# A change to a kernel

A Trainium2 kernel in Tile. Each change is traced through the code before it is run; then its result is given, and at the end why.

## The inputs

From the reference program:

~~~python
kernel_name = 'mk_conv_preact_d4_conv_nhwc96_2ac7f2'
~~~

The reference program's inputs, by name, type and shape:

~~~text
x: float32 [8, 64, 64, 96]
L0_conv_in_proj_w: float32 [384, 96]
L0_conv_conv_w: float32 [192, 1, 3, 3]
L0_conv_conv_b: float32 [192]
L0_conv_x_proj_weight: float32 [4, 38, 192]
L0_conv_dt_projs_weight: float32 [4, 192, 6]
L0_conv_dt_projs_bias: float32 [4, 192]
L0_conv_A_logs: float32 [768, 16]
L0_conv_Ds: float32 [768]
L0_conv_ln_gamma: float32 [192]
L0_conv_ln_beta: float32 [192]
L0_conv_out_proj_w: float32 [96, 192]
L1_conv_in_proj_w: float32 [384, 96]
L1_conv_conv_w: float32 [192, 1, 3, 3]
L1_conv_conv_b: float32 [192]
L1_conv_x_proj_w: float32 [4, 38, 192]
L1_conv_A_logs: float32 [4, 6]
L1_conv_Ds: float32 [4, 6, 32]
L1_conv_dt_bias: float32 [4, 6]
L1_conv_ln_w: float32 [192]
L1_conv_ln_b: float32 [192]
L1_conv_out_proj_w: float32 [96, 192]
L2_conv_in_proj_w: float32 [384, 96]
L2_conv_conv_w: float32 [192, 1, 3, 3]
L2_conv_conv_b: float32 [192]
L2_conv_x_proj_weight: float32 [4, 38, 192]
L2_conv_dt_projs_weight: float32 [4, 192, 6]
L2_conv_dt_projs_bias: float32 [4, 192]
L2_conv_A_logs: float32 [768, 16]
L2_conv_Ds: float32 [768]
L2_conv_out_norm_w: float32 [192]
L2_conv_out_norm_b: float32 [192]
L2_conv_out_proj_w: float32 [96, 192]
L3_conv_W1: float32 [384, 96]
L3_conv_b1: float32 [384]
L3_conv_W2: float32 [96, 384]
L3_conv_b2: float32 [96]
L3_conv_coef: float32 [384, 3]
~~~

## The kernel

This version passes the check below. Parts that the changes do not touch are left out, as marked.

~~~python
from contextlib import ExitStack
import numpy as np
import concourse.bass as bass
import concourse.tile as tile
from concourse import mybir
from concourse._compat import with_exitstack
F32 = mybir.dt.float32
AF = mybir.ActivationFunctionType
ALU = mybir.AluOpType
PSUM = bass.MemoryType.PSUM
DRAM = bass.MemoryType.DRAM
H = W = 64
L = H * W
DM = 96
NST = 16
RK = 6
XR = RK + 2 * NST
K = 4
LC = 512
NCH = L // LC
SEG = LC + 1
NCG = 6
NSG = 4
Q = 128
NQ = L // Q
HID = 384
C_IN = 0
C_XP = C_IN + 384
C_OUT = C_XP + K * 2 * XR
C_CW = C_OUT + 192
C_CB = C_CW + 18
C_D = C_CB + 2
C_G = C_D + 8
C_B = C_G + 2
C_DTB = C_B + 2
C_ALL = C_DTB + 8
LWC = 6 * RK + 2
K_SEL = 0
K_RED = K_SEL + 128
K_ID = K_RED + 32
K_GRP = K_ID + 128
K_TF = K_GRP + 96
K_TB = K_TF + 128
K_UF = K_TB + 128
K_UB = K_UF + 128
K_LW = K_UB + 128
K_DIA = K_LW + 2 * LWC
K_S6 = K_DIA + 6
K_BLK = K_S6 + 4 * 96
K_UP = K_BLK + 192
K_DN = K_UP + 128
K_ALL = K_DN + 64
# ... lines 53 to 72 left out
):
    nc = tc.nc
    batch = x.shape[0]
    wp = ctx.enter_context(tc.tile_pool(name="weights", bufs=1))
    def resident(name, src, shape):
        t = wp.tile(shape, F32, name=name)
        nc.sync.dma_start(t, src)
        return t
# ... lines 81 to 91 left out
    ident = cst[:, K_ID : K_ID + 128]
    group = cst[:DM, K_GRP : K_GRP + 96]
    zero = wp.tile([128, NSG], F32, name="zero")
    nc.vector.memset(zero, 0.0)
    eps = wp.tile([128, 1], F32, name="eps")
    nc.vector.memset(eps, 1e-5)
    avg = wp.tile([DM, DM], F32, name="avg")
    nc.vector.memset(avg, 1.0 / 192)
    row = wp.tile([128, DM], F32, name="row")
# ... lines 101 to 104 left out
    def skip_sum(name, w):
        d = wp.tile([DM, 2], F32, name=name)
        nc.vector.tensor_add(d, w[:, C_D : C_D + 2], w[:, C_D + 2 : C_D + 4])
        nc.vector.tensor_add(d, d, w[:, C_D + 4 : C_D + 6])
        nc.vector.tensor_add(d, d, w[:, C_D + 6 : C_D + 8])
        return d
# ... lines 111 to 114 left out
    lin = wp.tile([128, 3], F32, name="lin")
    nc.vector.tensor_mul(lin, coef[:, :, 2], b1)
    nc.vector.tensor_add(lin, lin, coef[:, :, 1])
    b2 = wp.tile([128, DM], F32, name="b2")
    wdp = ctx.enter_context(tc.tile_pool(name="delta_weights", bufs=1, space=DRAM))
    with (
        tc.tile_pool(name="setup", bufs=2) as sp,
        tc.tile_pool(name="setup_ps", bufs=1, space=PSUM) as pp,
    ):
        wdts = []
        for i, (dtw, dtx, w) in enumerate(((dt0, dx0, w0s), (dt2, dx2, w2s))):
            left = sp.tile([RK, K * 192], F32, name="left")
            nc.sync.dma_start(left, dtx)
            right = sp.tile([RK, K * 192], F32, name="right")
            nc.sync.dma_start(right, dtw)
            wdt = sp.tile([DM, K, 2, 224], F32, name="wdt")
# ... lines 131 to 135 left out
            for k in range(K):
                pw = pp.tile([DM, 2, 192], F32, name="pw", bufs=2)
                for hf in range(2):
                    nc.tensor.matmul(
                        pw[:, hf, :],
                        left[:, k * 192 + hf * 96 : k * 192 + hf * 96 + 96],
                        right[:, k * 192 : k * 192 + 192],
                        start=True,
                        stop=True,
                    )
                nc.vector.tensor_copy(wdt[:, k, :, :DM], pw[:, :, :DM])
                nc.vector.tensor_copy(wdt[:, k, :, 128:], pw[:, :, DM:])
            wdts.append(wdp.tile([DM, K, 2, 224], F32, name=f"wdt{i}"))
            nc.sync.dma_start(wdts[i], wdt)
        ones = sp.tile([128, 128], F32, name="ones", bufs=1)
        nc.vector.memset(ones, 1.0)
        b3s = sp.tile([128, DM], F32, name="b3s", bufs=1)
        nc.sync.dma_start(b3s, b3.partition_broadcast(128))
        pb = pp.tile([128, DM], F32, name="pb")
        for m in range(3):
            c0 = sp.tile([128, 128], F32, name="c0")
            nc.vector.tensor_scalar_mul(c0, ones, coef[:, m, 0:1])
            nc.tensor.matmul(pb, c0, w2t[:, m, :], start=(m == 0), stop=(m == 2))
        nc.vector.tensor_add(b2, pb, b3s)
    xp = ctx.enter_context(tc.tile_pool(name="residual", bufs=1, space=DRAM))
    sb3 = wp.tile([DM, 2], F32, name="sb3")
    def block(j):
        return slice(j * 512, (j + 1) * 512)
    def group_norm(sp, pp, stats, sb):
        mv = sp.tile([DM, 2], F32, name="mv")
        nc.vector.bn_aggr(mv, stats)
        pm = pp.tile([DM, 512], F32, name="pm", tag="gn")
        nc.tensor.matmul(pm[:, 0:1], group, mv[:, 0:1], start=True, stop=True)
        dev = sp.tile([DM, 1], F32, name="dev")
        nc.vector.tensor_copy(sb[:, 1:2], pm[:, 0:1])
# ... lines 171 to 173 left out
        pv = pp.tile([DM, 512], F32, name="pv", tag="gn")
        nc.tensor.matmul(pv[:, 0:1], group, dev, start=True, stop=True)
        nc.scalar.activation(dev, pv[:, 0:1], AF.Sqrt, bias=eps[:DM])
        nc.vector.reciprocal(sb[:, 0:1], dev)
# ... lines 178 to 180 left out
    def load(pool, xd):
        xs = pool.tile([DM, L], F32, name="xs", bufs=1)
        for j in range(4):
            s = slice(j * 1024, (j + 1) * 1024)
            nc.sync.dma_start(xs[:, s], xd[:, s])
        return xs
    def project(xs, sb, w, y):
        with (
            tc.tile_pool(name="front", bufs=3) as fp,
            tc.tile_pool(name="front_ps", bufs=4, space=PSUM) as pp,
        ):
            for j in range(8):
                xn = fp.tile([DM, 512], F32, name="xn")
                nc.gpsimd.tensor_scalar(
                    xn, xs[:, block(j)], sb[:, 0:1], sb[:, 1:2], ALU.mult, ALU.add
                )
                for hf in range(2):
                    pf = pp.tile([DM, 512], F32, name="pf")
                    nc.tensor.matmul(
                        pf, w[:, C_IN + hf * 96 : C_IN + hf * 96 + 96], xn, start=True, stop=True
                    )
                    nc.scalar.copy(y[:, hf, block(j)], pf)
    def taps(y, rows, hf, acc):
        at, end = rows
        av = acc.rearrange("p (r c) -> p r c", c=64)
        xv = y[:, hf, :].rearrange("p (r c) -> p r c", c=64)
        for tap in (4, 0, 1, 2, 3, 5, 6, 7, 8):
            dy, dx = tap // 3 - 1, tap % 3 - 1
            r0, r1 = max(at, -dy), min(end, 64 - dy)
            c0, c1 = max(0, -dx), min(64, 64 - dx)
            src = xv[:, r0 + dy : r1 + dy, c0 + dx : c1 + dx]
            yield tap, src, av[:, r0 - at : r1 - at, c0:c1]
    def conv(w, y, u, rows, hf):
        out = u[:, hf, rows[0] * 64 : rows[1] * 64]
        for tap, src, dst in taps(y, rows, hf, out):
            cw = w[:, C_CW + hf * 9 + tap : C_CW + hf * 9 + tap + 1]
            if tap == 4:
                nc.vector.tensor_scalar_mul(dst, src, cw)
            else:
                nc.vector.scalar_tensor_tensor(dst, src, cw, dst, ALU.mult, ALU.add)
        silu(w, u, rows, hf, out)
    def diagonals(dg, w):
        for n in range(18):
            nc.gpsimd.tensor_scalar_mul(
                dg[:, n, :], ident[:DM, :DM], w[:, C_CW + n : C_CW + n + 1]
            )
    def conv_pe(dg, y, j, hf, acc):
        for tap, src, dst in taps(y, (8 * j, 8 * j + 8), hf, acc):
            nc.tensor.matmul(dst, dg[:, 9 * hf + tap, :], src, start=(tap == 4), stop=(tap == 8))
    def silu(w, u, rows, hf, acc):
        nc.scalar.activation(
            u[:, hf, rows[0] * 64 : rows[1] * 64],
            acc,
            AF.Silu,
            bias=w[:, C_CB + hf : C_CB + hf + 1],
        )
    def back(xs, xd, w, sb, u, y, stats):
        with (
            tc.tile_pool(name="back", bufs=2) as bp,
            tc.tile_pool(name="back_ps", bufs=2, space=PSUM) as pp,
            tc.tile_pool(name="back_ps1", bufs=1, space=PSUM) as pp1,
            tc.manual_schedule(),
        ):
            live = {}
            def gate(j):
                xn = bp.tile([DM, 512], F32, name="xn")
                nc.gpsimd.tensor_scalar(
                    xn, xs[:, block(j)], sb[:, 0:1], sb[:, 1:2], ALU.mult, ALU.add
                )
                for hf in range(2):
                    pz = pp.tile([DM, 512], F32, name="pz")
                    nc.tensor.matmul(
                        pz,
                        w[:, C_IN + 192 + hf * 96 : C_IN + 288 + hf * 96],
                        xn,
                        start=True,
                        stop=True,
                    )
                    nc.scalar.activation(u[:, hf, block(j)], pz, AF.Silu)
            def centre(j):
                s = block(j)
                pm = pp.tile([DM, 512], F32, name="pm")
                for hf in range(2):
                    nc.tensor.matmul(pm, avg, y[:, hf, s], start=(hf == 0), stop=(hf == 1))
                nc.vector.tensor_sub(
                    y[:, :, s], y[:, :, s], pm.unsqueeze(1).to_broadcast([DM, 2, 512])
                )
                live["sq", j] = sq = bp.tile([DM, 2, 512], F32, name="sq", bufs=4)
                nc.scalar.activation(sq, y[:, :, s], AF.Square)
            def deviation(g):
                pv = pp1.tile([128, 512], F32, name="pv")
# ... lines 272 to 280 left out
                live["rs", g] = rs = bp.tile([128, 512], F32, name="rs")
                nc.scalar.activation(rs, pv, AF.Sqrt, bias=eps)
            def invert(g):
                nc.vector.reciprocal(live["rs", g], live["rs", g])
            def scale(j):
                s, at = block(j), slice(32 * (j % 4), 32 * (j % 4) + 1)
                pr = pp1.tile([DM, 512], F32, name="pr")
                nc.tensor.matmul(pr, row[at, :], live["rs", j // 4][at, :], start=True, stop=True)
                for hf in range(2):
                    nc.vector.scalar_tensor_tensor(
# ... lines 291 to 306 left out
            def finish(j):
                s = block(j)
                po = pp1.tile([DM, 512], F32, name="po")
# ... lines 310 to 330 left out
    def view(t, wh, at, n):
        if not wh:
            return t[:, at : at + n]
        return t.rearrange("p (h w) -> p w h", w=64)[:, at // 64 : (at + n) // 64, :]
    def cut(t, wh):
        return t.rearrange("p (w h) -> p w h", h=64) if wh else t
    def selective_scan(w, wdt, a, d, u, y):
        av4 = a.rearrange("p (k c g) -> p k c g", k=K, c=NCG)
        steps = [
            (k, c)
            for k in range(K)
            for c in (range(NCH) if k < 2 else range(NCH - 1, -1, -1))
        ]
        units = NCG
        weights = {}
        total = len(steps) * units
        with (
            tc.tile_pool(name="dram", bufs=2, space=DRAM) as dp,
            tc.tile_pool(name="chunk", bufs=2) as cp,
            tc.tile_pool(name="soft", bufs=1) as tp,
            tc.tile_pool(name="scan", bufs=3) as gp,
            tc.tile_pool(name="state", bufs=2) as stp,
            tc.tile_pool(name="p_misc", bufs=1, space=PSUM) as pmp,
            tc.tile_pool(name="p_y", bufs=1, space=PSUM) as pyp,
            tc.manual_schedule(),
        ):
            made = {}
            def prepare(i):
# ... lines 359 to 362 left out
                if i in (0, 2, NCH + 2, 2 * NCH + 2):
                    j = (i + NCH - 1) // NCH
                    weights[j] = cp.tile([DM, 2, 224], F32, name="wk")
                    nc.sync.dma_start(weights[j], wdt[:, j])
                pv = pyp.tile([128, LC], F32, name="pv", tag="py")
# ... lines 368 to 372 left out
                raw1 = tp.tile([128, LC], F32, name="raw1")
                nc.scalar.copy(raw1[:DM], pv[:DM])
                pv = pyp.tile([128, LC], F32, name="pv", tag="py")
                for hi in range(2):
# ... lines 377 to 380 left out
                raw0 = tp.tile([128, LC], F32, name="raw0")
                nc.scalar.copy(raw0, pv)
                bcd = dp.tile([32, LC], F32, name="bcd")
                nc.sync.dma_start(bcd, raw0[DM:])
                def copies(at, pool, name):
                    t = pool.tile([128, NSG, LC], F32, name=name)
                    src = bcd[at : at + NST].rearrange("(g n) l -> n g l", n=4)
                    for n in range(4):
                        nc.sync.dma_start(
                            t[32 * n : 32 * n + 32],
                            src[n : n + 1].to_broadcast([32, NSG, LC]),
                        )
                    return t
# ... lines 394 to 399 left out
                dd = dp.tile([192, LC], F32, name="dd")
                def repeat(hf):
                    dx = cp.tile([128, 3, LC], F32, name="dx")
                    src = dd[hf * 96 : hf * 96 + 96].rearrange("(q c) l -> c q l", c=32)
                    for n in range(4):
                        nc.sync.dma_start(dx[32 * n : 32 * n + 32], src)
                    m["dx"].append(dx)
# ... lines 407 to 412 left out
                du = tp.tile([DM, 2, LC], F32, name="du")
                for hf in range(2):
                    nc.gpsimd.tensor_mul(cut(du[:, hf, :], wh), cut(delta[hf], wh), uv[hf])
                m["du"] = du
                dud = dp.tile([32, 2, LC], F32, name="dud")
                nc.sync.dma_start(dud, du[64:96])
                m["du2"] = du2 = tp.tile([128, 2, LC], F32, name="du2")
# ... lines 420 to 423 left out
            def groups(t):
                return t[:, 1:].rearrange("p (g s) -> p g s", s=SEG)[:, :, :LC]
            def places(t, n, rev):
                return t[:, rev : n * SEG + rev].rearrange("p (g s) -> p g s", s=SEG)[
                    :, :, SEG - 1 if rev else 0
                ]
            def enter(t):
                i, n = t // units, t % units
                k, c = steps[i]
                first = c == (0 if k < 2 else NCH - 1)
                db = gp.tile([128, NSG * SEG + 1], F32, name="db")
                src = zero if first else states[i - 1][:, NSG * n : NSG * n + NSG]
                nc.scalar.copy(places(db, NSG, int(k >= 2)), src)
                made[i]["db", n] = db
            def spread(t):
                m, n = made[t // units], t % units
                rows = slice(32 * (n % 3), 32 * (n % 3) + 32)
                m["pu"] = pu = pmp.tile([128, LC], F32, name="pu", tag="misc")
                nc.tensor.matmul(pu, sel[rows, :], m["du"][rows, n // 3, :], start=True, stop=True)
            def with_b(t):
                m, n = made[t // units], t % units
                pool = n % 3 == 2
                (nc.gpsimd if pool else nc.vector).tensor_mul(
                    groups(m["db", n]),
                    (m["du2"][:, n // 3, :] if pool else m["pu"])
                    .unsqueeze(1)
                    .to_broadcast([128, NSG, LC]),
                    m["b"],
                )
            def decays(t, p):
                i, n = t // units, t % units
                k, _ = steps[i]
                dst = das[p][:, 1:].rearrange("p (g s) -> p g s", s=SEG)
                for g in range(2):
                    gs = 2 * p + g
                    nc.scalar.activation(
                        dst[:, g, :LC],
                        made[i]["dx"][n // 3][:, n % 3, :],
                        AF.Exp,
                        scale=av4[:, k, n, gs : gs + 1],
                    )
            def scan(t, p):
                i, n = t // units, t % units
                k, _ = steps[i]
                rev = int(k >= 2)
                way = slice(None, None, -1) if rev else slice(None)
                at = slice(2 * p * SEG + rev, 2 * (p + 1) * SEG + rev)
                if p == 0:
                    made[i]["h", n] = gp.tile([128, NSG * SEG + 1], F32, name="h", bufs=5)
# ... lines 473 to 480 left out
            def leave(t, more):
                i, n = t // units, t % units
                k, _ = steps[i]
                h = groups(made[i]["h", n])
                if n == 0:
                    states[i] = stp.tile([128, NCG * NSG], F32, name="state")
                nc.scalar.copy(
                    states[i][:, NSG * n : NSG * n + NSG], h[:, :, 0 if k >= 2 else LC - 1]
                )
                if more:
                    prepare_part(i + 1)
                nc.gpsimd.tensor_mul(h, h, made[i]["c"])
            def total_y(i, hf):
                k, c = steps[i]
                wh = k % 2 == 1
                py = pyp.tile([128, LC], F32, name="py", tag="py")[:DM]
                nc.tensor.matmul(
                    py,
                    skip[:, hf, :] if k == 0 else ident[:DM, :DM],
                    view((u if k == 0 else y)[:, hf, :], wh, c * LC, LC),
                    start=True,
                    stop=False,
                )
# ... lines 504 to 515 left out
            def prepare_part(i):
                if i < len(steps):
                    if i not in going:
                        going[i] = prepare(i)
                    next(going[i], None)
            dg = cp.tile([128, NSG, LC], F32, name="c").rearrange("p a b -> p (a b)")
            dg = dg[:DM, : 18 * DM].rearrange("p (n m) -> p n m", n=18)
            diagonals(dg, w)
            skip = tp.tile([DM, 2, DM], F32, name="skip")
            for hf in range(2):
                nc.gpsimd.tensor_scalar_mul(skip[:, hf, :], ident[:DM, :DM], d[:, hf : hf + 1])
            with tc.tile_pool(name="p_conv", bufs=2, space=PSUM) as pvp:
                def conv_block(n):
                    acc = pvp.tile([DM, 2, LC], F32, name="acc")
                    for hf in range(2):
                        conv_pe(dg, y, n, hf, acc[:, hf, :])
                    return n, acc
                def silu_block(n, acc):
                    for hf in range(2):
                        silu(w, u, (8 * n, 8 * n + 8), hf, acc[:, hf, :])
# ... lines 536 to 553 left out
            with tc.tile_pool(name="p_da", bufs=1, space=PSUM) as pap:
                das = [pap.tile([128, 2 * SEG + 1], F32, name=f"da{p}") for p in range(2)]
# ... lines 556 to 565 left out
                for t in range(total + 2):
# ... lines 567 to 584 left out
                    if n % 3 == 1 and t > 1:
                        nc.scalar.copy(*sums)
                    elif n == 0:
                        prepare_part(i + 1)
# ... lines 589 to 601 left out
    def chunked_scan(w, d, u, y):
        xproj = w[:, C_XP : C_XP + K * 2 * XR].rearrange("p (k j r) -> p k j r", k=K, j=2)
        yr = y.rearrange("p j (h w) -> p j w h", w=64)
        with tc.tile_pool(name="both", bufs=1) as bo, tc.tile_pool(name="bcd", bufs=1, space=DRAM) as bdp:
            cc = bo.tile([128, K_UP - K_TF], F32, name="cc")
            nc.sync.dma_start(cc, consts[:, K_TF:K_UP])
            lw_fixed = cc[:, K_LW - K_TF : K_DIA - K_TF].rearrange("p (i r) -> p i r", i=2)
            lw = bo.tile([128, 2, NQ, LWC], F32, name="lw")
            for i in range(2):
                (nc.gpsimd.tensor_copy if i else nc.vector.tensor_copy)(
                    lw[:, i, :, :], lw_fixed[:, i : i + 1, :].to_broadcast([128, NQ, LWC])
                )
            bts = [bo.tile([DM, 4 * Q], F32, name=f"bt{n}") for n in range(2)]
            for bt in bts:
                nc.gpsimd.memset(bt, 0.0)
            bcds = [bdp.tile([32, L], F32, name=f"bcd{k}") for k in range(K)]
            for o in range(2):
                with tc.tile_pool(name="order", bufs=1) as op:
                    chunked_order(o, w, d, xproj, u, y, yr, cc, lw, bts, bcds, op)
    def chunked_order(o, w, d, xproj, u, y, yr, cc, lw, bts, bcds, op):
        def part(at, n):
            return cc[:, at - K_TF : at - K_TF + n]
# ... lines 624 to 627 left out
        same = part(K_BLK, 192)[:DM]
        xt = op.tile([128, NQ, 192], F32, name="xt")
        xd = op.tile([128, NQ, 2, RK + NST], F32, name="xd")
        dt = op.tile([128, NQ, 2, RK], F32, name="dt")
        d_end = op.tile([128, NQ, 2, RK], F32, name="d_end")
        with (
            tc.tile_pool(name="turn", bufs=2) as cp,
            tc.tile_pool(name="pt", bufs=2, space=PSUM) as ptp,
            tc.tile_pool(name="px", bufs=1, space=PSUM) as pxp,
            tc.tile_pool(name="pc", bufs=1, space=PSUM) as pcp,
            tc.tile_pool(name="pr", bufs=2, space=PSUM) as prp,
            tc.tile_pool(name="acc", bufs=2, space=PSUM) as acp,
        ):
            if o == 0:
                dg = cp.tile([DM, 18, DM], F32, name="dg", bufs=1)
                diagonals(dg, w)
                for rows in ((0, 16), (16, 32), (32, 48), (48, 56)):
                    for hf in range(2):
                        conv(w, y, u, rows, hf)
                for hf in range(2):
                    acc = acp.tile([DM, 512], F32, name="acc")
                    conv_pe(dg, y, 7, hf, acc)
                    silu(w, u, (56, 64), hf, acc)
            for j in range(2):
                for i in range(2):
                    k = o + 2 * i
                    pr = prp.tile([128, 4 * Q], F32, name="pr")
# ... lines 655 to 663 left out
                    bcs = cp.tile([128, 4 * Q], F32, name="bcs")
# ... lines 665 to 670 left out
            for c in range(NQ):
                if o == 0:
                    uv = [u[:, hf, c * Q : (c + 1) * Q] for hf in range(2)]
                else:
                    uc = cp.tile([DM, 2, Q], F32, name="uc", bufs=4)
                    nc.gpsimd.tensor_copy(cut(uc[:, 0, :], True), view(u[:, 0, :], True, c * Q, Q))
                    nc.scalar.copy(cut(uc[:, 1, :], True), view(u[:, 1, :], True, c * Q, Q))
                    uv = [uc[:, hf, :] for hf in range(2)]
                pt = ptp.tile([128, 192], F32, name="pt")
                for hf in range(2):
                    nc.tensor.transpose(pt[:, hf * 96 : hf * 96 + 96], uv[hf], ident[:DM, :DM])
                (nc.vector.tensor_copy if c % 2 else nc.scalar.copy)(xt[:, c, :], pt)
                if c % 4 == 0:
                    px = pxp.tile([128, 4, 2, RK + NST], F32, name="px")
# ... lines 685 to 694 left out
            for i in range(2):
                k = o + 2 * i
                bias = r1s[:, k * RK : (k + 1) * RK]
                nc.vector.tensor_add(
                    dt[:, :, i, :],
                    xd[:, :, i, 0:RK],
                    bias.unsqueeze(1).to_broadcast([128, NQ, RK]),
                )
            nc.scalar.activation(dt, dt, AF.Softplus)
            for i in range(2):
# ... lines 705 to 707 left out
                nc.vector.tensor_mul(
                    dt_a, dt[:, :, i, :], a.unsqueeze(1).to_broadcast([128, NQ, RK])
                )
                pe = pcp.tile([128, NQ, RK], F32, name="pe")
                nc.tensor.matmul(pe, past[i], dt_a, start=True, stop=True)
                nc.scalar.activation(d_end[:, :, i, :], pe, AF.Exp)
            nc.vector.tensor_mul(d_end, d_end, dt)
        with (
            tc.tile_pool(name="quad", bufs=3) as qp,
            tc.tile_pool(name="chunk1", bufs=4) as cp,
            tc.tile_pool(name="state1", bufs=3) as stp,
            tc.tile_pool(name="p_quad", bufs=2, space=PSUM) as pqp,
            tc.tile_pool(name="p_seg", bufs=2, space=PSUM) as psg,
            tc.tile_pool(name="p_y", bufs=1, space=PSUM) as pyp,
            tc.tile_pool(name="p_st", bufs=1, space=PSUM) as pst,
            tc.manual_schedule(),
        ):
            quads = {}
            count = [0]
            def quad(i, base):
                m = quads[i, base] = {}
                here = slice(base * Q, (base + 4) * Q)
                src = bcds[o + 2 * i]
                bt = bts[count[0] % 2]
                count[0] += 1
                nc.sync.dma_start(bt[:NST], src[:NST, here])
                cr = qp.tile([DM, 4 * Q], F32, name="cr", bufs=2)
                for h in range(RK):
                    nc.sync.dma_start(cr[NST * h : NST * h + NST], src[NST:, here])
                pl = pqp.tile([128, 2, 256], F32, name="pl", tag="quad")
                for part, at in ((0, RK), (1, 0)):
                    for j in range(4):
                        nc.tensor.matmul(
                            pl[32 * j : 32 * j + 32, part, :Q],
                            lw[:, i, base + j, at : at + 32],
                            tris[i],
                            start=True,
                            stop=True,
                        )
                yield
                m["lr"] = lr = qp.tile([128, 2, Q], F32, name="lr", bufs=4)
                nc.scalar.copy(lr, pl[:, :, :Q])
                m["rr"] = rr = qp.tile([128, RK, Q], F32, name="rr")
                nc.gpsimd.tensor_mul(
                    rr,
                    lr[:, 1:2, :].to_broadcast([128, RK, Q]),
                    heads.unsqueeze(2).to_broadcast([128, RK, Q]),
                )
                yield
                pd = pqp.tile([128, 4, Q], F32, name="pd", tag="quad")
                for j in range(4):
                    nc.tensor.matmul(
                        pd[:DM, j, :], sel6[:, j, :], lr[:, 0, :], start=True, stop=True
                    )
                cb = pqp.tile([128, 4, Q], F32, name="cb", tag="quad")
                for j in range(4):
                    at = slice(j * Q, j * Q + Q)
                    nc.tensor.matmul(cb[:, j, :], bt[:, at], cr[:, at], start=True, stop=True)
                yield
                m["ec"] = ec = qp.tile([DM, 4, Q], F32, name="ec")
                nc.scalar.activation(ec, pd[:DM], AF.Exp)
                m["cbm"] = cbm = qp.tile([128, 4, Q], F32, name="cbm", bufs=4)
                nc.vector.tensor_mul(cbm, cb, tris[i].unsqueeze(1).to_broadcast([128, 4, Q]))
                m["ce"] = ce = qp.tile([DM, 4, Q], F32, name="ce", bufs=4)
                nc.gpsimd.tensor_mul(ce, ec, cr.rearrange("p (j t) -> p j t", j=4))
            items = []
            for n in range(NQ):
# ... lines 775 to 777 left out
            def by_head(v, n):
                return v.unsqueeze(2).to_broadcast([128, RK, n])
            def sums(n):
                for e in (n, n + 1):
                    i, c = items[e]
                    live[e] = it = {"sg": psg.tile([128, 2, 4, Q], F32, name="sg")}
                    if e + 2 < len(items):
                        it["bw"] = bw = cp.tile([128, RK, NST], F32, name="bw")
                        nc.gpsimd.tensor_mul(
                            bw,
                            xd[:, c, i, RK : RK + NST]
                            .unsqueeze(1)
                            .to_broadcast([128, RK, NST]),
                            by_head(d_end[:, c, i, :], NST),
                        )
                for p in range(2):
                    for e in (n, n + 1):
                        i, c = items[e]
                        m, j = quads[i, c - c % 4], c % 4
                        rows = slice(32 * j, 32 * j + 32)
                        nc.tensor.matmul(
                            live[e]["sg"][:, p, :3, :],
                            m["lr"][rows, 0, :],
                            m["rr"][rows, 3 * p : 3 * p + 3, :],
                            start=True,
                            stop=True,
                        )
            def decays(n):
                for e in (n, n + 1):
                    i, c = items[e]
                    it = live[e]
                    it["wt"] = wt = cp.tile([128, RK, Q], F32, name="wt")
# ... lines 810 to 814 left out
                    it["xdt"] = xdt = cp.tile([128, RK, 32], F32, name="xdt")
                    nc.gpsimd.tensor_mul(
                        xdt,
                        xt[:, c, :].rearrange("p (h d) -> p h d", h=RK),
                        by_head(dt[:, c, i, :], 32),
                    )
            def shares(n):
                if "bw" not in live[n]:
                    return
                st = pst.tile([DM, 2, 192], F32, name="st")
                for e in (n, n + 1):
# ... lines 826 to 828 left out
                    nc.tensor.matmul(
                        st[:, i, :],
                        it["bw"].rearrange("p h n -> p (h n)"),
                        xt[:, c, :],
                        start=True,
                        stop=True,
                    )
            def weights(n):
                for e in (n, n + 1):
                    i, c = items[e]
                    m, j, it = quads[i, c - c % 4], c % 4, live[e]
                    nc.vector.tensor_mul(
                        it["wt"],
                        it["wt"],
                        m["cbm"][:, j : j + 1, :].to_broadcast([128, RK, Q]),
                    )
            def advance(n):
                for e in (n, n + 1):
# ... lines 847 to 849 left out
                    if "st" in it:
                        new = stp.tile([DM, 192], F32, name=f"state{i}")
                        if states[i] is None:
                            nc.vector.tensor_mul(new, it["st"], same)
                        else:
                            own = stp.tile([DM, 192], F32, name="own", bufs=1)
                            nc.vector.tensor_mul(own, it["st"], same)
                            last = Q - 1 if i == 0 else 0
                            nc.vector.scalar_tensor_tensor(
                                new,
# ... lines 860 to 866 left out
            def outputs(n):
                py = pyp.tile([DM, 2, 2, Q], F32, name="py")
                for e in (n, n + 1):
# ... lines 870 to 872 left out
                    for hf in range(2):
                        for q in range(3):
                            h = 3 * hf + q
                            nc.tensor.matmul(
                                py[32 * q : 32 * q + 32, i, hf, :],
                                it["xdt"][:, h, :],
                                it["wt"][:, h, :],
                                start=True,
                                stop=it["before"] is None,
                            )
                        if it["before"] is not None:
                            nc.tensor.matmul(
# ... lines 885 to 887 left out
                                start=False,
                                stop=True,
                            )
            def add_y(n):
                for e in (n, n + 1):
                    i, c = items[e]
                    py = live.pop(e)["py"]
                    if o == 0 and e < NQ:
                        for hf in range(2):
                            at = slice(c * Q, c * Q + Q)
                            nc.vector.scalar_tensor_tensor(
                                y[:, hf, at],
# ... lines 900 to 906 left out
                    if o == 0:
                        yv = y[:, :, c * Q : c * Q + Q]
                    else:
                        yv = yr[:, :, 2 * c : 2 * c + 2, :]
                        py = py.rearrange("p j (w h) -> p j w h", h=64)
# ... lines 912 to 919 left out
                def at(f, t):
                    if 0 <= t < NQ:
                        f(2 * t)
# ... lines 923 to 929 left out
                    next(going[key], None)
                at(weights, n + 1)
                at(advance, n + 1)
                at(add_y, n)
    def spectral_layer(xd, sb, dst):
        with tc.tile_pool(name="spec", bufs=1) as lp, tc.tile_pool(name="spec2", bufs=2) as sp:
            xs = load(lp, xd)
            filters = lp.tile([128, 192], F32, name="filters")
            nc.sync.dma_start(filters, consts[:, K_UP:])
            up, down = filters[:64, :128], filters[:, 128:]
            xn = lp.tile([DM, L], F32, name="xn")
            xt = lp.tile([64, 64, DM], F32, name="xt", tag="turn")
            x1 = lp.tile([64, 128, DM], F32, name="x1")
            g = lp.tile([128, 128, DM], F32, name="g")
            with tc.tile_pool(name="ps0", bufs=4, space=PSUM) as pp:
                for j in range(8):
                    s = slice(j * 512, (j + 1) * 512)
                    nc.gpsimd.tensor_scalar(
                        xn[:, s], xs[:, s], sb[:, 0:1], sb[:, 1:2], ALU.mult, ALU.add
                    )
                for h0 in range(0, 64, 4):
                    pt = pp.tile([64, 4, DM], F32, name="pt", tag="t")
                    for i in range(4):
                        nc.tensor.transpose(
                            pt[:, i, :], xn[:, (h0 + i) * 64 : (h0 + i) * 64 + 64], ident[:DM, :DM]
                        )
                    nc.vector.tensor_copy(xt[:, h0 : h0 + 4, :], pt)
                for c0 in range(0, DM, 4):
                    pt = pp.tile([64, 4, 128], F32, name="pt", tag="t")
                    for i in range(4):
                        nc.tensor.matmul(pt[:, i, :], xt[:, :, c0 + i], up, start=True, stop=True)
                    dv = x1[:, :, c0 : c0 + 4].rearrange("p w c -> p c w")
                    if c0 % 8:
                        nc.scalar.copy(dv, pt)
                    else:
                        nc.vector.tensor_copy(dv, pt)
            with (
                tc.tile_pool(name="ps1", bufs=2, space=PSUM) as pp,
                tc.tile_pool(name="ps3", bufs=3, space=PSUM) as ph,
            ):
                for w0_ in range(0, 128, 4):
                    p2 = pp.tile([DM, 4, 128], F32, name="p2")
                    for i in range(4):
                        nc.tensor.matmul(p2[:, i, :], x1[:, w0_ + i, :], up, start=True, stop=True)
                    x2 = sp.tile([DM, 4 * 128], F32, name="x2")
                    nc.scalar.copy(x2, p2.rearrange("p a b -> p (a b)"))
                    f = sp.tile([128, 3, 4 * 128], F32, name="f")
                    for m in range(3):
                        p3 = ph.tile([128, 4 * 128], F32, name="p3")
                        nc.tensor.matmul(
                            p3, w3as[:, m * 128 : (m + 1) * 128], x2, start=True, stop=True
                        )
                        nc.scalar.activation(
# ... lines 983 to 991 left out
                    p4 = pp.tile([128, 4, DM], F32, name="p4")
                    for i in range(4):
                        for m in range(3):
                            nc.tensor.matmul(
                                p4[:, i, :],
                                f[:, m, i * 128 : (i + 1) * 128],
                                w2t[:, m, :],
                                start=(m == 0),
                                stop=(m == 2),
                            )
                    nc.vector.tensor_add(
                        g[:, w0_ : w0_ + 4, :], p4, b2.unsqueeze(1).to_broadcast([128, 4, DM])
                    )
            with tc.tile_pool(name="ps2", bufs=3, space=PSUM) as pp:
                g2 = lp.tile([128, 64, DM], F32, name="g2", tag="turn")
                for c0 in range(0, DM, 8):
                    p5 = pp.tile([128, 8, 64], F32, name="p5")
                    for i in range(8):
                        nc.tensor.matmul(p5[:, i, :], g[:, :, c0 + i], down, start=True, stop=True)
                    dv = g2[:, :, c0 : c0 + 8].rearrange("p h c -> p c h")
                    if c0 % 16:
                        nc.scalar.copy(dv, p5)
                    else:
                        nc.vector.tensor_copy(dv, p5)
                for h0 in range(0, 64, 4):
                    p6 = pp.tile([64, 4, DM], F32, name="p6")
                    nc.tensor.matmul(p6, down, g2[:, h0 : h0 + 4, :], start=True, stop=True)
                    p7 = pp.tile([64, 4, DM], F32, name="p7", bufs=2)
                    for i in range(4):
                        nc.tensor.transpose(
                            p7[:, i, :], xs[:, (h0 + i) * 64 : (h0 + i) * 64 + 64], ident[:DM, :DM]
                        )
                    res = sp.tile([64, 4, DM], F32, name="res")
                    nc.scalar.copy(res, p7)
                    nc.vector.tensor_add(res, res, p6)
                    nc.sync.dma_start(dst[:, h0 : h0 + 4, :], res)
    for b in range(batch):
        xd = xp.tile([DM, L], F32, name="xd")
        layers = (
            (w0s, lambda u, y: selective_scan(w0s, wdts[0], a0s, dsum[0], u, y)),
            (w1s, lambda u, y: chunked_scan(w1s, dsum[1], u, y)),
            (w2s, lambda u, y: selective_scan(w2s, wdts[1], a2s, dsum[2], u, y)),
        )
        with tc.tile_pool(name="layers", bufs=1) as uyp:
            u = uyp.tile([DM, 2, L], F32, name="u")
            y = uyp.tile([DM, 2, L], F32, name="y")
            stats = uyp.tile([DM, 8, 6], F32, name="stats")
            sbs = [uyp.tile([DM, 2], F32, name=f"sb{n}") for n in range(3)] + [sb3]
            for n in range(4):
                with (
                    tc.tile_pool(name="between", bufs=1) as rp,
                    tc.tile_pool(name="gn_ps", bufs=1, space=PSUM) as gp,
                ):
                    if n == 0:
                        xs = rp.tile([DM, L], F32, name="xs")
                        with (
                            tc.tile_pool(name="load", bufs=1) as lp,
                            tc.tile_pool(name="load_ps", bufs=2, space=PSUM) as pp,
                        ):
                            src = x[b : b + 1].rearrange("b h w c -> (b h w) c")
                            src = src.rearrange("(t p) c -> p t c", p=128)
                            tok = lp.tile([128, 32, DM], F32, name="tok")
                            for j in range(4):
                                eng = nc.sync if j % 2 == 0 else nc.scalar
                                eng.dma_start(
                                    tok[:, j * 8 : j * 8 + 8, :], src[:, j * 8 : j * 8 + 8, :]
                                )
                            for j in range(8):
                                pt = pp.tile([DM, 4, 128], F32, name="pt")
                                for i in range(4):
                                    nc.tensor.transpose(pt[:, i, :], tok[:, 4 * j + i, :], ident)
                                nc.scalar.copy(xs[:, block(j)], pt.rearrange("p a b -> p (a b)"))
                                nc.vector.bn_stats(stats[:, j, :], xs[:, block(j)])
                                nc.sync.dma_start(xd[:, block(j)], xs[:, block(j)])
                    else:
                        xs = load(rp, xd)
                        back(xs, xd, layers[n - 1][0], sbs[n - 1], u, y, stats)
                    group_norm(rp, gp, stats, sbs[n])
                    if n < 3:
                        project(xs, sbs[n], layers[n][0], y)
# ... lines 1072 to 1075 left out
def _constants():
# ... lines 1077 to 1092 left out
        c[:, K_S6 + 96 * j : K_S6 + 96 * j + 96] = r == 32 * j + s[:, :96] // NST
    c[:DM, K_BLK : K_BLK + 192] = r[:DM] // NST == np.arange(192)[None, :] // 32
    c[:DM, K_GRP : K_GRP + 96] = (r[:DM] // 3 == s[:, :DM] // 3) / 3.0
    f = np.minimum(m, 128 - m)
    keep_up = np.where(f <= 32, 1.0, 0.0)
    keep_dn = np.where(f < 32, 1.0, np.where(f == 32, 0.5, 0.0))
    wave = np.cos(2 * np.pi * (m[:, None, None] * (m[None, :, None] - m[None, None, :]) % 128) / 128)
    low_up = np.einsum("k,kij->ij", keep_up, wave) / 128
    low_dn = np.einsum("k,kij->ij", keep_dn, wave) / 128
    c[:64, K_UP : K_UP + 128] = 2 * low_up[:, ::2].T
    c[:, K_DN : K_DN + 64] = low_dn[::2, :].T
    return c.astype(np.float32)
def _halves(v):
    v = np.asarray(v)
    lead = v.shape[:-1]
    v = v.reshape(*lead, 2, DM)
    return np.moveaxis(v, -1, 0).reshape(DM, -1)
def _pack(in_proj, conv_w, conv_b, x_proj, ds, gamma, beta, out_proj, dt_bias=None):
    xproj = np.asarray(x_proj).reshape(K, XR, 2, DM).transpose(3, 0, 2, 1).reshape(DM, -1)
    conv = np.asarray(conv_w).reshape(2, DM, 9).transpose(1, 0, 2).reshape(DM, -1)
    parts = [
# ... lines 1114 to 1120 left out
        _halves(beta),
        np.zeros((DM, 8), np.float32) if dt_bias is None else _halves(dt_bias),
    ]
    return np.ascontiguousarray(np.concatenate(parts, axis=1))
def _arrays(inputs):
# ... lines 1126 to 1167 left out
    return {
# ... lines 1169 to 1180 left out
        "w3b": np.ascontiguousarray(w3b),
        "b3": i[p + "b2"],
        "consts": _constants(),
    }
def kernel(**inputs):
# ... lines 1186 to 1189 left out
    for name, a in _arrays(inputs).items():
        a = np.ascontiguousarray(a)
        arrays[f"in_{name}_dram"] = a
        args.append(
            nc.dram_tensor(
# ... lines 1195 to 1198 left out
    args.append(nc.dram_tensor("out_0_dram", shape, F32, kind="ExternalOutput").ap())
    with tile.TileContext(nc) as tc:
        tile_vision_stack(tc, *args)
    r = _run(nc, [arrays], core_ids=[0])
    return r.results[0]["out_0_dram"]
~~~

## The check

Each version is built for the chip and then run in the instruction-level simulator with its race detector on. The run must end, and the outputs must be finite and agree with the reference within bounds. A version can fail by a data race, a semaphore race, a deadlock, NaN or inf, wrong values, a read of memory that it has not written, or a refusal by the build. The simulator fills memory that was never written with NaN and refuses most reads of bytes that still belong to an earlier tile. Tile gives a tile its slot at its first write; tiles of one tag take their slots in the order in which the code first writes them, while other ready work may be reordered; a deadlock over slots is found when the kernel is built.

## Change 1, to the kernel above

~~~diff
--- before.py
+++ after.py
@@ -936,11 +936,18 @@
             xs = load(lp, xd)
             filters = lp.tile([128, 192], F32, name="filters")
             nc.sync.dma_start(filters, consts[:, K_UP:])
-            up, down = filters[:64, :128], filters[:, 128:]
-            xn = lp.tile([DM, L], F32, name="xn")
-            xt = lp.tile([64, 64, DM], F32, name="xt", tag="turn")
-            x1 = lp.tile([64, 128, DM], F32, name="x1")
+            up, down = filters[:, :128], filters[:, 128:]
+            down2 = lp.tile([128, 2, 64], F32, name="down2")
+            nc.gpsimd.tensor_copy(down2, down.unsqueeze(1).to_broadcast([128, 2, 64]))
+            up0 = lp.tile([128, 128], F32, name="up0")
+            nc.gpsimd.memset(up0[64:], 0.0)
+            nc.gpsimd.tensor_copy(up0[:64], up[:64])
+            xn = lp.tile([DM, L + 64], F32, name="xn")
+            nc.gpsimd.memset(xn[:, L:], 0.0)
+            xt = lp.tile([128, 64, DM], F32, name="xt", tag="turn")
+            x1 = lp.tile([128, 64, DM], F32, name="x1")
             g = lp.tile([128, 128, DM], F32, name="g")
+            gv = g.rearrange("p (j w) c -> p j w c", j=2)
             with tc.tile_pool(name="ps0", bufs=4, space=PSUM) as pp:
                 for j in range(8):
                     s = slice(j * 512, (j + 1) * 512)
@@ -948,29 +955,35 @@
                         xn[:, s], xs[:, s], sb[:, 0:1], sb[:, 1:2], ALU.mult, ALU.add
                     )
                 for h0 in range(0, 64, 4):
-                    pt = pp.tile([64, 4, DM], F32, name="pt", tag="t")
+                    pt = pp.tile([128, 4, DM], F32, name="pt", tag="t")
                     for i in range(4):
                         nc.tensor.transpose(
-                            pt[:, i, :], xn[:, (h0 + i) * 64 : (h0 + i) * 64 + 64], ident[:DM, :DM]
+                            pt[:, i, :], xn[:, (h0 + i) * 64 : (h0 + i) * 64 + 128], ident[:DM, :DM]
                         )
                     nc.vector.tensor_copy(xt[:, h0 : h0 + 4, :], pt)
                 for c0 in range(0, DM, 4):
                     pt = pp.tile([64, 4, 128], F32, name="pt", tag="t")
                     for i in range(4):
-                        nc.tensor.matmul(pt[:, i, :], xt[:, :, c0 + i], up, start=True, stop=True)
+                        nc.tensor.matmul(pt[:, i, :], xt[:, :, c0 + i], up0, start=True, stop=True)
                     dv = x1[:, :, c0 : c0 + 4].rearrange("p w c -> p c w")
-                    if c0 % 8:
-                        nc.scalar.copy(dv, pt)
-                    else:
-                        nc.vector.tensor_copy(dv, pt)
+                    nc.vector.tensor_copy(dv[:64], pt[:, :, :64])
+                    nc.scalar.copy(dv[64:], pt[:, :, 64:])
             with (
                 tc.tile_pool(name="ps1", bufs=2, space=PSUM) as pp,
                 tc.tile_pool(name="ps3", bufs=3, space=PSUM) as ph,
             ):
-                for w0_ in range(0, 128, 4):
+                for w0_ in range(0, 64, 2):
                     p2 = pp.tile([DM, 4, 128], F32, name="p2")
-                    for i in range(4):
-                        nc.tensor.matmul(p2[:, i, :], x1[:, w0_ + i, :], up, start=True, stop=True)
+                    for i in range(2):
+                        for j in range(2):
+                            rows = slice(64 * j, 64 * j + 64)
+                            nc.tensor.matmul(
+                                p2[:, 2 * j + i, :],
+                                x1[rows, w0_ + i, :],
+                                up[rows],
+                                start=True,
+                                stop=True,
+                            )
                     x2 = sp.tile([DM, 4 * 128], F32, name="x2")
                     nc.scalar.copy(x2, p2.rearrange("p a b -> p (a b)"))
                     f = sp.tile([128, 3, 4 * 128], F32, name="f")
@@ -1000,19 +1013,26 @@
                                 stop=(m == 2),
                             )
                     nc.vector.tensor_add(
-                        g[:, w0_ : w0_ + 4, :], p4, b2.unsqueeze(1).to_broadcast([128, 4, DM])
-                    )
-            with tc.tile_pool(name="ps2", bufs=3, space=PSUM) as pp:
+                        gv[:, :, w0_ : w0_ + 2, :],
+                        p4.rearrange("p (j w) c -> p j w c", j=2),
+                        b2.unsqueeze(1).unsqueeze(1).to_broadcast([128, 2, 2, DM]),
+                    )
+            with (
+                tc.tile_pool(name="ps2", bufs=3, space=PSUM) as pp,
+                tc.tile_pool(name="spec4", bufs=5) as rp,
+            ):
                 g2 = lp.tile([128, 64, DM], F32, name="g2", tag="turn")
-                for c0 in range(0, DM, 8):
-                    p5 = pp.tile([128, 8, 64], F32, name="p5")
-                    for i in range(8):
-                        nc.tensor.matmul(p5[:, i, :], g[:, :, c0 + i], down, start=True, stop=True)
-                    dv = g2[:, :, c0 : c0 + 8].rearrange("p h c -> p c h")
-                    if c0 % 16:
-                        nc.scalar.copy(dv, p5)
+                for c0 in range(0, DM, 4):
+                    p5 = pp.tile([128, 4, 2, 64], F32, name="p5")
+                    for i in range(4):
+                        nc.tensor.matmul(
+                            p5[:, i, :, :], g[:, :, c0 + i], down2, start=True, stop=True
+                        )
+                    dv = g2[:, :, c0 : c0 + 4].rearrange("p h c -> p c h")
+                    if c0 % 8:
+                        nc.scalar.copy(dv, p5[:, :, 0, :])
                     else:
-                        nc.vector.tensor_copy(dv, p5)
+                        nc.vector.tensor_copy(dv, p5[:, :, 0, :])
                 for h0 in range(0, 64, 4):
                     p6 = pp.tile([64, 4, DM], F32, name="p6")
                     nc.tensor.matmul(p6, down, g2[:, h0 : h0 + 4, :], start=True, stop=True)
@@ -1021,7 +1041,7 @@
                         nc.tensor.transpose(
                             p7[:, i, :], xs[:, (h0 + i) * 64 : (h0 + i) * 64 + 64], ident[:DM, :DM]
                         )
-                    res = sp.tile([64, 4, DM], F32, name="res")
+                    res = rp.tile([64, 4, DM], F32, name="res")
                     nc.scalar.copy(res, p7)
                     nc.vector.tensor_add(res, res, p6)
                     nc.sync.dma_start(dst[:, h0 : h0 + 4, :], res)
@@ -1099,7 +1119,7 @@
     wave = np.cos(2 * np.pi * (m[:, None, None] * (m[None, :, None] - m[None, None, :]) % 128) / 128)
     low_up = np.einsum("k,kij->ij", keep_up, wave) / 128
     low_dn = np.einsum("k,kij->ij", keep_dn, wave) / 128
-    c[:64, K_UP : K_UP + 128] = 2 * low_up[:, ::2].T
+    c[:, K_UP : K_UP + 128] = np.tile(2 * low_up[:, ::2].T, (2, 1))
     c[:, K_DN : K_DN + 64] = low_dn[::2, :].T
     return c.astype(np.float32)
 def _halves(v):
~~~

### Trace

1. The hunks, in order.
- H1: `up` widens to `filters[:, :128]`. New SBUF tiles are `down2` [128,2,64] and `up0` [128,128], both written by GpSimd. `xn` grows to L+64 with a zeroed tail. `xt` becomes [128,64,96] (tag "turn") and `x1` becomes [128,64,96]. `gv` is a view of `g`.
- H2: transposes take 128 columns of `xn` into `pt` [128,4,96]. The first up-matmul uses `up0`. `pt` [64,4,128] is evacuated in two halves, by VectorE and ScalarE, into the two partition halves of `x1`.
- H3: the `w0_` loop steps by 2 to 64. Four matmuls into `p2` [96,4,128] take operands at partitions 0 or 64.
- H4: the add into `g` goes through `gv`. New pool "spec4" has bufs=5. `p5` becomes [128,4,2,64] with `down2` as the moving operand.
- H5: `res` moves to "spec4".
- H6: the K_UP constant is tiled to 128 rows.

2. H1 writers before first reads.
- `filters` is written whole by the DMA from `consts[:, K_UP:]`.
- `down2` is written whole by one copy from `down`.
- `up0[64:]` comes from the memset and `up0[:64]` from the copy. Both are SBUF, both start at a quadrant (64 and 0), and the partitions are disjoint.
- The neighbouring GpSimd instructions (the `down2` copy, the `up0` writes, the `xn` tail memset, the eight `tensor_scalar`) read only `filters`, `xs` and `sb`. None reads what another wrote.
- `xn[:, :4096]` comes from the eight `tensor_scalar` and `xn[:, 4096:4160]` from the memset. Every byte has a writer.

3. SBUF space per partition.
- `xs` 16384, `filters` 768, `xn` 16640 (was 16384).
- "turn" 24576, unchanged because `xt` and `g2` are both 64·96·4.
- `x1` 24576 (was 49152), `g` 49152, `down2` 512, `up0` 512.
- "spec4" 5·1536 = 7680, while `sp` loses 2·1536 = 3072.
- Net change: −24576 + 256 + 1024 + 7680 − 3072 = −18688 bytes. The total shrinks.

4. Transposes. Does the 128-wide slice overrun `xn`?
- h0=0, i=0 reads columns 0..128. h0=32, i=1 reads 2112..2240. h0=60, i=3 reads 4032..4160, which is exactly L+64.
- The output [128,96] fits `pt[:, i, :]`, and `pt` is 4·96·4 = 1536 B, within one bank.
- Partitions 0..63 of `xt[:, h, :]` hold image row h. Partitions 64..127 hold row h+1, or zeros for h=63. All of it is finite.

5. First up-matmul.
- `xt[:, :, c0+i]` is [128,64] stationary, `up0` is [128,128] moving, and the output is [64,128].
- The contraction over partitions 64..127 multiplies finite values by `up0[64:]` = 0, so the sum equals the old one.
- `pt` is 4·128·4 = 2048 B, one bank. All four matmuls have start and stop set and use disjoint columns.

6. The split evacuation. Do `nc.vector.tensor_copy(dv[:64], pt[:, :, :64])` and `nc.scalar.copy(dv[64:], pt[:, :, 64:])` collide?
- Both read the same bank on partitions 0..63. The Trainium skill, "PSUM — Partial Sum Buffer", states that a ScalarE read together with a VectorE read of one bank and quadrant collides, even at disjoint columns.
- Both reads are of one tile by two engines. Tile serializes such a same-bank pair within a tensor, so they are ordered and only overlap is lost.
- The ScalarE copy reads partitions 0..63 and writes 64..127. Both starts are quadrant starts with 64 partitions. The Trainium skill does not say whether ScalarE may shift partitions this way, so a build refusal here is left as a small open risk.
- Layout: `x1[64j + h, w, c]` holds the old `x1[h, 64j + w, c]`. For c0 = 0..92, all 96 channels and both halves are written.

7. H3 values.
- At w0_=0: slot 0 is (j=0, i=0), W=0; slot 2 is (j=1, i=0), W=64; slot 1 is W=1; slot 3 is W=65.
- At w0_=30 the slots hold W = 30, 31, 94, 95. At w0_=62 they hold 62, 63, 126, 127.
- `x1[rows, ...]` and `up[rows]` start at the same partition, and H6 makes `up[64:]` equal to `up[:64]`. The arithmetic matches the old code.

8. H3 banks. Do the four matmuls collide?
- `p2 = pp.tile([DM, 4, 128], F32, name="p2")` is 4·128·4 = 2048 B, so all four slots lie in one bank. Each output covers partitions 0..95, quadrants 0 to 2.
- With `rows = slice(64 * j, 64 * j + 64)` the contraction is 64 deep. The Trainium skill, "TensorE: Matmul & The Clock Gate", states that the row tile position follows the operands' start partition, and that matmuls in distinct row groups run concurrently, a few ns apart. So j=0 is the row tile at 0 and j=1 the row tile at 64.
- The issue order is (i0,j0), (i0,j1), (i1,j0), (i1,j1), so the row tile alternates on every instruction.
- The Trainium skill, "PSUM — Partial Sum Buffer", states that different row tiles may not access one bank at the same time and that software must synchronise them. It measured error 1004 at four or more fp32 columns, and these matmuls write 128 columns each.
- What orders the pair? Tile gives two TensorE instructions queue order only, which does not suffice across row tiles. The matmuls write disjoint slots and read disjoint partitions, so no data dependency links them. No printed line puts a wait between them, and no line gives each j its own PSUM tile.
- The old loop used the row tile at 0 for all four matmuls, so the conflict is new. It arises on the first trip, w0_=0, between `p2[:, 0, :]` and `p2[:, 2, :]`.

9. The lines between `p3` and `p4` (983 to 991) are left out. The printed parts act per column of `f`, so the slot order carries through to `p4[:, i, :]`.

10. H4 add.
- `gv[p, j, w, c]` = `g[p, 64j + w, c]`, and slot 2j+i of `p4` goes to `gv[:, j, w0_+i, :]`, matching step 7.
- Over 32 trips all 128 columns of `g` are written. The add has one PSUM input and three free dims.

11. `p5`.
- The tile is 4·2·64·4 = 2048 B, one bank. Each matmul has K=128 and N=128 and writes the old result twice.
- The copy takes `p5[:, :, 0, :]` [128,4,64] into `dv` [128,4,64], one engine per tile.
- Banks in "ps2" are 3 + 3 + 2 = 8, as before. For c0 = 0..92 all of `g2` is written.
- `g2` takes the "turn" slot after the last read of `xt` in the ps0 phase, which depends on nothing later, so no slot cycle forms.

12. `res` in "spec4" is written by `nc.scalar.copy(res, p7)` before the add and the DMA. Five slots only loosen the rotation.

13. Weighing.
- Values, bounds and space close in steps 2 to 5, 7 and 9 to 12.
- The partition-shifting copy of step 6 is an unproven build risk, and it would come first if real.
- The fault of step 8 rests on printed lines and is present on every trip: alternating row tiles write the single bank of `p2` with nothing between them.
- The forecast is a PSUM bank conflict, reported as a data race at the first `p2` pair.

Verdict before the run: it fails with a data race (chance of passing: 17 in 100).

### Result

The version failed with a data race.

~~~text
PsumBankConflict: PSUM bank conflict (core 0): PE WRITE(p2_17575) and the earlier PE WRITE(p2_17575) both use PSUM bank 0, partitions 0-31, and nothing orders them: the earlier instruction is PE instruction #5018 and engine PE is only synchronized with PE instructions through #5017. PSUM collision: two Tensor Engine matmuls from different row tiles (stationary operands at SBUF partitions 0 and 64, tiling mode 64x128) write the same PSUM bank quadrant (partitions 0-95 and 0-95) without ordering. The PE array runs different row tiles of one tiling mode concurrently; on trn2 this is NRT error 1004 (PSUM_COLLISION) at 4 or more fp32 columns per matmul and silently wrong sums at 1-2 columns.
Prior Instruction I-17576 :  PE Matmult wait:S[Activation_49]>=3277 out=[dt.float32@p2_17575_set:[[512, 96], [1, 128]]] in=[dt.float32@filters_17281_set:[[192, 64], [1, 128]], dt.float32@x1_17291_set:[[6144, 64], [1, 96]]] start_tensor_calc=True stop_tensor_calc=True tile_size=(64, 128) tile_position=(0, 0) 
Current Instruction I-17577 :  PE Matmult out=[dt.float32@p2_17575_set+256:[[512, 96], [1, 128]]] in=[dt.float32@filters_17281_set+12288:[[192, 64], [1, 128]], dt.float32@x1_17291_set+393216:[[6144, 64], [1, 96]]] start_tensor_calc=True stop_tensor_calc=True tile_size=(64, 128) tile_position=(64, 0) 
~~~

## Trying a fix

Step 8 found this fault. I-17576, at tile_position (0, 0), and I-17577, at (64, 0), write two slots of the one-bank tile p2_17575, whose second slot starts at +256; PE is synchronized only through #5017, not with #5018. Each j needs its own bank.

~~~diff
--- before.py
+++ after.py
@@ -974,10 +974,11 @@
             ):
                 for w0_ in range(0, 64, 2):
-                    p2 = pp.tile([DM, 4, 128], F32, name="p2")
-                    for i in range(2):
-                        for j in range(2):
-                            rows = slice(64 * j, 64 * j + 64)
+                    x2 = sp.tile([DM, 4 * 128], F32, name="x2")
+                    for j in range(2):
+                        rows = slice(64 * j, 64 * j + 64)
+                        p2 = pp.tile([DM, 2, 128], F32, name="p2")
+                        for i in range(2):
                             nc.tensor.matmul(
-                                p2[:, 2 * j + i, :],
+                                p2[:, i, :],
                                 x1[rows, w0_ + i, :],
                                 up[rows],
@@ -985,6 +986,7 @@
                                 stop=True,
                             )
-                    x2 = sp.tile([DM, 4 * 128], F32, name="x2")
-                    nc.scalar.copy(x2, p2.rearrange("p a b -> p (a b)"))
+                        nc.scalar.copy(
+                            x2[:, 256 * j : 256 * j + 256], p2.rearrange("p a b -> p (a b)")
+                        )
                     f = sp.tile([128, 3, 4 * 128], F32, name="f")
                     for m in range(3):
~~~

Each p2 tile now takes one row tile, and two live tiles never share a bank. A slot is reused only after its copy has read it. The banks stay at 2 for p2, 2 for p4 and 3 for p3, seven in all. The halves fill columns 0 to 255 and 256 to 511 of x2 in the same slot order. The remaining risk is a fault past the first p2 pair, where the run stopped, or in left-out lines 983 to 991. Chance of passing: 90 in 100.

The patched version passed the check.

The run confirms the separate tiles and the two copies into `x2` in the simulator; the patched version was not run on a chip. The patch cures the fault. It gives up the row tile alternating on every matmul and the single copy into `x2`; the 64-row split stays. "whose second slot starts at +256" is false: `+256` is slot 2, the third of four; slot 1 starts at 128. No other printed place needs mending.

## Why change 1 failed

The rule is in the message and in the Trainium skill, "PSUM — Partial Sum Buffer", which agree: different row tiles of one tiling mode must not write one bank and 32-partition quadrant at once, and software has to order them. The kernel before the change also packed four matmuls into `p2`, but with `up = filters[:64, :128]` all ran on the row tile at 0, where queue order suffices.

On a chip the run would be expected to end in an error: that page reports error 1004 at four or more fp32 columns. This kernel on a chip: not run.

The trace in hindsight. Step 8 decided it, naming the bank, the row tiles at 0 and 64, and the pair `p2[:, 0, :]` and `p2[:, 2, :]`.

The open doubt of step 6 is settled for the build and simulator: the version built, `nc.scalar.copy(dv[64:], pt[:, :, 64:])` writes `x1` ahead of the conflict, and the patched version keeps it. On a chip: not run. Step 9 rested on left-out lines between `p3` and `p4`. The patched version keeps those lines, the slot order and the `gv` mapping of step 10, and its outputs agree with the reference within bounds.

To carry over. When a change makes neighbouring matmuls use different row tiles, check that the outputs of each row tile go to a PSUM tile of their own, or that something orders the writes that share a bank and quadrant; disjoint columns of one 2 KiB tile still share the bank.
